# A change to a kernel

A Trainium2 kernel in Tile for eight cores. Each change is traced through the code before it is run; then its result is given, and at the end why.

## The inputs

From the reference program:

~~~python
kernel_name = 'mk_xattn_ffn_d1_seqx_r8_feebc7'
~~~

The reference program's inputs, by name, type and shape, before any split over the cores:

~~~text
x: bfloat16 [64, 128, 128]
ctx_768: bfloat16 [64, 77, 96]
L0_xattn_w_q: bfloat16 [128, 1024]
L0_xattn_w_kv: bfloat16 [96, 2048]
L0_xattn_w_out: bfloat16 [1024, 128]
L0_xattn_b_out: bfloat16 [128]
L0_ffn_router_w: bfloat16 [8, 128]
L0_ffn_w1: bfloat16 [8, 176, 128]
L0_ffn_w2: bfloat16 [8, 128, 176]
L0_ffn_w3: bfloat16 [8, 176, 128]
L0_ffn_sw1: bfloat16 [176, 128]
L0_ffn_sw2: bfloat16 [128, 176]
L0_ffn_sw3: bfloat16 [176, 128]
~~~

## The kernel

This version passes the check below.

~~~python
from contextlib import ExitStack
import concourse.bass as bass
from concourse import mybir
from concourse.masks import make_identity
AF = mybir.ActivationFunctionType
ALU = mybir.AluOpType
F32 = mybir.dt.float32
BF16 = mybir.dt.bfloat16
F16 = mybir.dt.float16
NB = 8
NPAIR = 4
P = 128
NK = 77
NH = 16
EPS = 1e-5
def input_shard_spec():
    ax = ("core_a", "core_b", "hbm")
    return {"x": (ax, None, None), "ctx_768": (ax, None, None)}
def kernel(tc, ins, outs):
    nc = tc.nc
    x, ctx = ins["x"], ins["ctx_768"]
    out = outs[0]
    wq, wkv, wout, bout = (ins["L0_xattn_" + n] for n in ("w_q", "w_kv", "w_out", "b_out"))
    rw, w1, w2, w3, sw1, sw2, sw3 = (
        ins["L0_ffn_" + n] for n in ("router_w", "w1", "w2", "w3", "sw1", "sw2", "sw3")
    )
    ET = mybir.EngineType
    with ExitStack() as st:
        cst = st.enter_context(tc.tile_pool(name="cst", bufs=1))
        wk = st.enter_context(tc.tile_pool(name="wk", bufs=2))
        ps = st.enter_context(tc.tile_pool(name="ps", bufs=4, space=bass.MemoryType.PSUM))
        px = st.enter_context(tc.tile_pool(name="px", bufs=2, space=bass.MemoryType.PSUM))
        pp = st.enter_context(tc.tile_pool(name="pp", bufs=1, space=bass.MemoryType.PSUM))
        st.enter_context(tc.manual_schedule(engines={ET.PE, ET.Activation, ET.DVE, ET.Pool, ET.SP}))
        def bank(dt=F32, pool=px):
            return pool.tile([P, 512 if dt == F32 else 1024], dt, name="bank", tag="bank")
        x_sb = cst.tile([P, NPAIR, 2, P], BF16, name="x_sb")
        xv = x[:, :, :].rearrange("(a h) (q j) f -> a (h q) j f", h=2, j=2)
        nc.sync.dma_start(out=x_sb[:, 0, :, :], in_=xv[0])
        ctx_sb = cst.tile([P, 5, 96], BF16, name="ctx_sb")
        cflat = ctx[:, :, :].rearrange("b k f -> (b k) f")
        nc.scalar.dma_start(out=ctx_sb[:, 0:4, :], in_=cflat[0:512, :].rearrange("(t p) f -> p t f", p=P))
        wkv_sb = cst.tile([96, 2048], BF16, name="wkv_sb")
        nc.scalar.dma_start(out=wkv_sb[:], in_=wkv[:, :])
        nc.sync.dma_start(out=ctx_sb[0:104, 4, :], in_=cflat[512:616, :])
        wq_sb = cst.tile([P, 1024], BF16, name="wq_sb")
        nc.sync.dma_start(out=wq_sb[:], in_=wq[:, :])
        nc.sync.dma_start(out=x_sb[:, 1:4, :, :], in_=xv[1:4].rearrange("a p j f -> p a j f"))
        b_sb = cst.tile([P, P], BF16, name="b_sb")
        nc.sync.dma_start(out=b_sb[:], in_=bout[:].unsqueeze(0).broadcast_to([P, P]))
        wout_sb = cst.tile([P, 8, P], BF16, name="wout_sb")
        nc.sync.dma_start(out=wout_sb[:], in_=wout[:, :].rearrange("(c p) f -> p c f", p=P))
        rw_sb = cst.tile([8, P], BF16, name="rw_sb")
        nc.sync.dma_start(out=rw_sb[:], in_=rw[:, :])
        identb = cst.tile([P, P], BF16, name="identb")
        make_identity(nc, identb[:])
        mhalf = cst.tile([P, 2], F32, name="mhalf")
        nc.gpsimd.memset(mhalf[:], -0.5)
        V = cst.tile([NK, NB, NH, 65], BF16, name="V")
        nc.gpsimd.memset(V[:, :, :, 64:65], 1.0)
        identh = cst.tile([P, P], F16, name="identh")
        nc.vector.tensor_copy(identh[:], identb[:])
        def ln_stats(src, nm):
            stt = wk.tile([P, 2, 6], F32, name="st" + nm)
            mv = wk.tile([P, 2, 2], F32, name="mv" + nm)
            for j in range(2):
                nc.vector.bn_stats(stt[:, j, :], src[:, j, :])
            for j in range(2):
                nc.vector.bn_aggr(mv[:, j, :], stt[:, j, :])
            rs = wk.tile([P, 2], F32, name="rs" + nm)
            nc.gpsimd.tensor_scalar(rs[:], mv[:, :, 1], EPS, None, op0=ALU.add)
            nc.gpsimd.tensor_tensor(rs[:], rs[:], mhalf[:], op=ALU.pow)
            return mv, rs
        def ln_apply(src, dst, mr, eng):
            mv, rs = mr
            for j in range(2):
                eng.tensor_scalar(
                    dst[:, j, :], src[:, j, :], mv[:, j, 0:1], rs[:, j:j + 1], op0=ALU.subtract, op1=ALU.mult
                )
        xb = cst.tile([P, NPAIR, 2, P], F32, name="xb")
        QT = cst.tile([P, 8, NPAIR, 2, P], BF16, name="QT")
        KT = cst.tile([P, 8, 616], BF16, name="KT")
        ctxT = cst.tile([96, 640], BF16, name="ctxT")
        xns, xnTs, lns = {}, {}, {}
        def ctx_transpose():
            pt = bank(BF16)
            for t in range(5):
                n = P if t < 4 else 104
                nc.tensor.transpose(pt[0:96, t * P:t * P + n], ctx_sb[0:n, t, :], identb[0:n, 0:n])
            nc.vector.tensor_copy(ctxT[:, 0:616], pt[0:96, 0:616])
        def p_stats(a):
            lns[a] = ln_stats(x_sb[:, a, :, :], "1")
        def p_apply(a):
            xns[a] = wk.tile([P, 2, P], F16, name="xn")
            ln_apply(x_sb[:, a, :, :], xns[a], lns[a], nc.vector if a == 0 else nc.gpsimd)
        def p_xb(a):
            nc.gpsimd.tensor_tensor(
                xb[:, a, :, :], x_sb[:, a, :, :], b_sb[:].unsqueeze(1).broadcast_to([P, 2, P]), op=ALU.add
            )
        def p_xT(a):
            xnTs[a] = wk.tile([P, 2 * P], F16, name="xnT")
            if a:
                nc.sync.dma_start_transpose(
                    out=xnTs[a][:].rearrange("p (j n) -> p j n", j=2), in_=xns[a][:].rearrange("p j f -> p (j f)")
                )
                return
            pt = bank(F16)
            for j in range(2):
                nc.tensor.transpose(pt[:, j * P:(j + 1) * P], xns[a][:, j, :], identh[:])
            nc.vector.tensor_copy(xnTs[a][:], pt[:, 0:2 * P])
        def p_k(a, c0, n, ev):
            pk = bank()
            for i in range(n):
                c = c0 + i
                nc.tensor.matmul(
                    pk[:, i * 154:(i + 1) * 154], lhsT=wkv_sb[:, c * P:(c + 1) * P],
                    rhs=ctxT[:, a * 154:(a + 1) * 154], start=True, stop=True,
                )
            ev(KT[:, c0:c0 + n, a * 154:(a + 1) * 154], pk[:, 0:n * 154].rearrange("p (c n) -> p c n", c=n))
        def p_q(a, c0, ev):
            pq = bank()
            for i in range(2):
                c = c0 + i
                nc.tensor.matmul(
                    pq[:, i * 256:(i + 1) * 256], lhsT=wq_sb[:, c * P:(c + 1) * P], rhs=xnTs[a][:], start=True, stop=True
                )
            ev(QT[:, c0:c0 + 2, a, :, :].rearrange("p c j n -> p c (j n)"), pq[:].rearrange("p (c n) -> p c n", c=2))
        def p_v(b, g, ev):
            pv = bank()
            nc.tensor.matmul(
                pv[0:NK, :], lhsT=ctxT[:, b * NK:(b + 1) * NK],
                rhs=wkv_sb[:, 1024 + g * 512:1024 + (g + 1) * 512], start=True, stop=True,
            )
            ev(V[:, b, g * 8:(g + 1) * 8, 0:64], pv[0:NK, :].rearrange("p (h d) -> p h d", h=8))
        act, dve = nc.scalar.copy, nc.vector.tensor_copy
        def kv_units(a):
            u = [lambda c0=c0, n=n, e=e: p_k(a, c0, n, e) for c0, n, e in ((0, 3, dve), (3, 3, dve), (6, 2, act))]
            u += [lambda b=b, g=g: p_v(b, g, dve if g else act) for b in (2 * a, 2 * a + 1) for g in range(2)]
            return u
        def q_units(a):
            return [lambda c0=c0: p_q(a, c0, act) for c0 in range(0, 8, 2)]
        wn, wT = {}, {}
        for nm in ("1", "3"):
            wn[nm] = cst.tile([P, 13, P], BF16, name="wn" + nm)
            wT[nm] = cst.tile([P, 13, P], BF16, name="wT" + nm)
        w2n = cst.tile([P, 9, 176], BF16, name="w2n")
        w2p = cst.tile([P, 13, P], BF16, name="w2p")
        nc.gpsimd.memset(w2p[:, 12, 48:128], 0.0)
        w2T = cst.tile([P, 13, P], BF16, name="w2T")
        rwT = cst.tile([P, 8], BF16, name="rwT")
        def load_moe_weights():
            for nm, w, s in (("1", w1, sw1), ("3", w3, sw3)):
                nc.sync.dma_start(
                    out=wn[nm][:, 0:11, :],
                    in_=w[:, :, :].rearrange("e i h -> (e i) h").rearrange("(p t) h -> p t h", t=11),
                )
                nc.sync.dma_start(out=wn[nm][:, 11, :], in_=s[0:128, :])
                nc.sync.dma_start(out=wn[nm][0:48, 12, :], in_=s[128:176, :])
            nc.sync.dma_start(out=w2n[:, 0:8, :], in_=w2[:, :, :].rearrange("e f i -> f e i"))
            nc.sync.dma_start(out=w2n[:, 8, :], in_=sw2[:, :])
        def w13_unit(nm):
            nc.sync.dma_start_transpose(
                out=wT[nm][:, 0:12, :], in_=wn[nm][:, 0:12, :].rearrange("p t h -> p (t h)")
            )
            nc.sync.dma_start_transpose(out=wT[nm][:, 12, 0:48], in_=wn[nm][0:48, 12, :])
        def w2p_unit():
            w2f = w2n[:, 0:8, :].rearrange("f e i -> f (e i)").rearrange("f (m t) -> f t m", t=11)
            nc.gpsimd.tensor_copy(w2p[:, 0:11, :], w2f)
            nc.gpsimd.tensor_copy(w2p[:, 11:13, :].rearrange("f t m -> f (t m)")[:, 0:176], w2n[:, 8, :])
        def w2_unit():
            nc.sync.dma_start_transpose(out=w2T[:, 0:12, :], in_=w2p[:, 0:12, :].rearrange("f t m -> f (t m)"))
            nc.sync.dma_start_transpose(out=w2T[:, 12, :], in_=w2p[:, 12, :])
        def rw_unit():
            pt = bank(BF16)
            nc.tensor.transpose(pt[:, 0:8], rw_sb[:], identb[0:8, 0:8])
            dve(rwT[:], pt[:, 0:8])
        x1 = cst.tile([P, NPAIR, 2, P], F32, name="x1")
        xn2T = cst.tile([P, NPAIR, 2, P], F16, name="xn2T")
        grep = cst.tile([P, NPAIR, 2, 8, 16], BF16, name="grep")
        PTs, ons, onTs, x2s = {}, {}, {}, {}
        def s_unit(b):
            a, half = b // 2, b % 2
            cols = slice(half * 64, half * 64 + 64)
            PT = PTs[b] = wk.tile([NK, 2, 2, 4, P], BF16, name="PT")
            sps = []
            for g in range(2):
                sp = [bank(F32, ps), bank(F32, ps)]
                sps.append(sp)
                for jj in range(4):
                    for par in range(2):
                        c = g * 4 + jj
                        r = par * 64
                        nc.tensor.matmul(
                            sp[par][0:NK, jj * P:(jj + 1) * P].rearrange("p (n j) -> p n j", j=2),
                            lhsT=KT[r:r + 64, c, b * NK:(b + 1) * NK], rhs=QT[r:r + 64, c, a, :, cols].rearrange("p j n -> p n j"),
                            start=True, stop=True,
                        )
            for g in range(2):
                for par in range(2):
                    nc.scalar.activation(
                        PT[:, g, par, :, :], sps[g][par][0:NK, :].rearrange("p (h n) -> p h n", h=4), AF.Exp, scale=0.125
                    )
        def o_unit(b, g):
            if g == 0:
                ons[b] = wk.tile([P, NH, 64], F16, name="on")
            PT, on = PTs[b], ons[b]
            po = pp.tile([P, 2, 512], F32, name="po", tag="po")
            for par in range(2):
                for jj in range(4):
                    nc.tensor.matmul(
                        po[:, par, jj * 65:(jj + 1) * 65], lhsT=PT[:, g, par, jj, :],
                        rhs=V[:, b, g * 8 + 2 * jj + par, :], start=True, stop=True,
                    )
            pov = po[:, :, 0:260].rearrange("p k (j n) -> p k j n", n=65)
            rc = wk.tile([P, 2, 4], F32, name="rc")
            nc.vector.reciprocal(rc[:], pov[:, :, :, 64])
            nc.vector.tensor_tensor(
                on[:, g * 8:(g + 1) * 8, :].rearrange("p (j k) n -> p k j n", k=2), pov[:, :, :, 0:64],
                rc[:].unsqueeze(3).broadcast_to([P, 2, 4, 64]), op=ALU.mult,
            )
        def t_unit(b):
            a, half = b // 2, b % 2
            if half == 0:
                onTs[a] = wk.tile([P, 8, 2 * P], F16, name="onT")
            nc.sync.dma_start_transpose(
                out=onTs[a][:, :, half * P:(half + 1) * P], in_=ons[b][:].rearrange("p h d -> p (h d)")
            )
        def f1_unit(a):
            onT = onTs[a]
            pa = bank()
            for j in range(2):
                for c in range(8):
                    nc.tensor.matmul(
                        pa[:, j * P:(j + 1) * P], lhsT=onT[:, c, j::2], rhs=wout_sb[:, c, :], start=(c == 0), stop=(c == 7)
                    )
            nc.vector.tensor_tensor(
                x1[:, a, :, :], pa[:, 0:2 * P].rearrange("p (j f) -> p j f", j=2), xb[:, a, :, :], op=ALU.add
            )
            mr = ln_stats(x1[:, a, :, :], "2")
            x2s[a] = wk.tile([P, 2, P], F16, name="xn2")
            ln_apply(x1[:, a, :, :], x2s[a], mr, nc.gpsimd)
        def f2_unit(a):
            nc.sync.dma_start_transpose(out=xn2T[:, a, :, :], in_=x2s[a][:].rearrange("p j f -> p (j f)"))
        def f3_unit(a):
            pl = bank()
            for j in range(2):
                nc.tensor.matmul(pl[:, j * 8:(j + 1) * 8], lhsT=xn2T[:, a, j, :], rhs=rwT[:], start=True, stop=True)
            lg = wk.tile([P, 2, 8], F32, name="lg")
            nc.vector.tensor_copy(lg[:], pl[:, 0:16].rearrange("p (j e) -> p j e", j=2))
            m8 = wk.tile([P, 2, 8], F32, name="m8")
            gt = wk.tile([P, 2, 8], F32, name="gt")
            for j in range(2):
                nc.vector.max(m8[:, j, :], lg[:, j, :])
            for j in range(2):
                nc.vector.scalar_tensor_tensor(
                    gt[:, j, :], lg[:, j, :], m8[:, j, 1:2], lg[:, j, :], op0=ALU.is_ge, op1=ALU.mult
                )
            nc.gpsimd.tensor_copy(
                grep[:, a, :, :, :].rearrange("p j e r -> p (j e) r"),
                gt[:].rearrange("p j e -> p (j e)").unsqueeze(2).broadcast_to([P, 16, 16]),
            )
        yo = cst.tile([P, NPAIR, 2, P], BF16, name="yo")
        G = cst.tile([P, 2, 512], BF16, name="G")
        hTs, pys, p3s, ss, sgs = {}, {}, {}, {}, {}
        def g_unit(q):
            pg = bank()
            for i in range(4):
                nc.tensor.matmul(
                    pg[:, i * P:(i + 1) * P], lhsT=grep[:, 2 * q + i // 2, i % 2, :, :].rearrange("p e r -> p (e r)"),
                    rhs=identb[:], start=True, stop=True,
                )
            nc.vector.tensor_copy(G[:, q, :], pg[:])
        def rows(k):
            return P if k < 12 else 48
        turn = [0]
        def mbank():
            turn[0] += 1
            return bank(F32, px if turn[0] % 3 == 0 else ps)
        def h1_unit(q, k):
            n = rows(k)
            p1 = mbank()
            rhs = xn2T[:, 2 * q:2 * q + 2, :, :].rearrange("p a j n -> p (a j n)")
            nc.tensor.matmul(p1[0:n, :], lhsT=wT["1"][:, k, 0:n], rhs=rhs, start=True, stop=True)
            s = ss[q, k] = wk.tile([P, 512], BF16, name="s", bufs=4)
            nc.scalar.activation(s[0:n, :], p1[0:n, :], AF.Silu)
        def h3_unit(q, k):
            n = rows(k)
            p3 = mbank()
            rhs = xn2T[:, 2 * q:2 * q + 2, :, :].rearrange("p a j n -> p (a j n)")
            nc.tensor.matmul(p3[0:n, :], lhsT=wT["3"][:, k, 0:n], rhs=rhs, start=True, stop=True)
            p3s[q, k] = p3
            if k % 3 == 1:
                p3s[q, k] = wk.tile([P, 512], BF16, name="h3s", bufs=3)
                nc.scalar.copy(p3s[q, k][0:n, :], p3[0:n, :])
        def gate_unit(q, k):
            if k >= 11:
                sgs[q, k] = ss[q, k]
                return
            sg = sgs[q, k] = wk.tile([P, 512], BF16, name="sg", bufs=4)
            (nc.vector if k in (4, 8) else nc.gpsimd).tensor_tensor(sg[:], ss[q, k][:], G[:, q, :], op=ALU.mult)
        def mult_unit(q, k):
            n = rows(k)
            if k == 0:
                hTs[q] = wk.tile([P, 13, 512], BF16, name="hT")
            nc.vector.tensor_tensor(hTs[q][0:n, k, :], p3s[q, k][0:n, :], sgs[q, k][0:n, :], op=ALU.mult)
        def y_unit(q, k):
            n = rows(k)
            if (q, k) == (0, 0):
                po = pp.tile([P, 2, 512], F32, name="po", tag="po")
                pys[0], pys[1] = po[:, 0, :], po[:, 1, :]
            for i in range(4):
                nc.tensor.matmul(
                    pys[q][:, i * P:(i + 1) * P], lhsT=hTs[q][0:n, k, i * P:(i + 1) * P], rhs=w2T[0:n, k, :],
                    start=(k == 0 and i == 0), stop=(k == 12 and i == 3), skip_group_check=True,
                )
        def out_unit(a):
            nc.vector.tensor_tensor(
                yo[:, a, :, :].rearrange("p j f -> p (j f)"), pys[a // 2][:, (a % 2) * 256:(a % 2) * 256 + 256],
                x1[:, a, :, :].rearrange("p j f -> p (j f)"), op=ALU.add,
            )
        def run(units):
            for u in units:
                u()
        every = [cst.tile([P, 8, 2, P], BF16, name=f"every{a}") for a in range(NPAIR)]
        ov = out[:, :, :].rearrange("(r a h) (q j) f -> a r (h q) (j f)", r=8, h=2, j=2)
        def send(cc, a):
            inc = cc.remote_dma_broadcast_einops(
                every[a][:], yo[:, a, :, :], remote_sem=cc.sems[a], repeat="R p j f -> S p R j f"
            )
            cc.wait_inc(cc.sems[a], inc, acquire=[every[a][:]])
        def store(a):
            for r0, eng in ((0, nc.sync), (4, nc.sync)):
                eng.dma_start(
                    out=ov[a, r0:r0 + 4].rearrange("r p n -> p r n"),
                    in_=every[a][:, r0:r0 + 4, :, :].rearrange("p r j f -> p r (j f)"),
                )
        p_stats(0)
        ctx_transpose()
        p_apply(0)
        p_stats(1)
        kv = kv_units(0)
        run(kv[0:3])
        p_xT(0)
        p_apply(1)
        p_xT(1)
        run(q_units(0))
        run(kv[3:])
        load_moe_weights()
        for a in range(NPAIR):
            p_xb(a)
        w2p_unit()
        fillers = {}
        for a in range(1, NPAIR):
            u = kv_units(a) + q_units(a)
            fillers[2 * a - 2] = u[0:5]
            fillers[2 * a - 1] = u[5:]
        def slot(b):
            f = list(fillers.get(b, []))
            def fill(n=1):
                for _ in range(n):
                    if f:
                        f.pop(0)()
            s_unit(b)
            if b >= 1:
                o_unit(b - 1, 0)
            fill(2)
            if b >= 1:
                o_unit(b - 1, 1)
                t_unit(b - 1)
            if b == 0:
                rw_unit()
            if b == 1:
                w13_unit("1")
            if b == 2:
                w13_unit("3")
            if b == 4:
                w2_unit()
            if b >= 5 and b % 2 == 1:
                f3_unit((b - 5) // 2)
            fill(2)
            if b % 2 == 0 and b + 2 < NB and b // 2 + 2 < NPAIR:
                p_stats(b // 2 + 2)
                p_apply(b // 2 + 2)
                p_xT(b // 2 + 2)
            fill(1)
            if b >= 3 and b % 2 == 1:
                f1_unit((b - 3) // 2)
                f2_unit((b - 3) // 2)
            fill(9)
        for b in range(NB):
            slot(b)
        o_unit(7, 0)
        g_unit(0)
        o_unit(7, 1)
        t_unit(7)
        side = {
            1: [lambda: f3_unit(2)], 4: [lambda: f1_unit(3), lambda: f2_unit(3)],
            9: [lambda: f3_unit(3)], 12: [lambda: g_unit(1)],
        }
        steps = [(q, k) for q in range(2) for k in range(13)]
        def moe(i0, i1):
            for i in range(i0, i1):
                if i < 26:
                    h1_unit(*steps[i])
                if 2 <= i < 28:
                    h3_unit(*steps[i - 2])
                if 1 <= i < 27:
                    gate_unit(*steps[i - 1])
                if 2 <= i < 28:
                    mult_unit(*steps[i - 2])
                if i >= 4:
                    y_unit(*steps[i - 4])
                    if steps[i - 4][1] == 12:
                        q = steps[i - 4][0]
                        out_unit(2 * q)
                        out_unit(2 * q + 1)
                run(side.get(i, []))
        moe(0, 18)
        with tc.collective(replica_groups=[list(range(8))], shared_outs=[e[:] for e in every], sems=NPAIR) as cc:
            send(cc, 0)
            store(0)
            moe(18, 21)
            send(cc, 1)
            store(1)
            moe(21, 30)
            send(cc, 2)
            store(2)
            send(cc, 3)
            store(3)
~~~

## The check

Each version is built for the chip and then run in the instruction-level simulator with its race detector on. The run must end, and the outputs must be finite and agree with the reference within bounds. A version can fail by a data race, a semaphore race, a deadlock, NaN or inf, wrong values, a read of memory that it has not written, or a refusal by the build. The simulator fills memory that was never written with NaN and refuses most reads of bytes that still belong to an earlier tile. Tile gives a tile its slot at its first write; tiles of one tag take their slots in the order in which the code first writes them, while other ready work may be reordered; a deadlock over slots is found when the kernel is built. The race detector takes semaphore waits and drains, with what follows from them, as order. Queue order serves between TensorE's matmuls and transposes, except in the row-tile case below; on another engine it does not order a compute instruction's write after an earlier compute instruction's read, whatever the distance. It also counts as data races, when nothing orders them, two engines on one PSUM bank and 32-partition quadrant, reads included; two matmuls from different row tiles of one tiling mode into one bank and quadrant; and two Pool instructions in which different Q7 cores both read or both write the same 16 partitions, the cores being counted from each operand's start partition. A wait on an engine's compute instruction covers its earlier compute instructions. Most reads of SBUF or PSUM bytes last written under another tensor's name are refused, padding included.

## Change 1, to the kernel above

~~~diff
--- before.py
+++ after.py
@@ -40,8 +40,8 @@
         ctx_sb = cst.tile([P, 5, 96], BF16, name="ctx_sb")
         cflat = ctx[:, :, :].rearrange("b k f -> (b k) f")
         nc.scalar.dma_start(out=ctx_sb[:, 0:4, :], in_=cflat[0:512, :].rearrange("(t p) f -> p t f", p=P))
-        wkv_sb = cst.tile([96, 2048], BF16, name="wkv_sb")
-        nc.scalar.dma_start(out=wkv_sb[:], in_=wkv[:, :])
+        wkv_sb = cst.tile([P, 2048], BF16, name="wkv_sb")
+        nc.scalar.dma_start(out=wkv_sb[0:96, :], in_=wkv[:, :])
         nc.sync.dma_start(out=ctx_sb[0:104, 4, :], in_=cflat[512:616, :])
         wq_sb = cst.tile([P, 1024], BF16, name="wq_sb")
         nc.sync.dma_start(out=wq_sb[:], in_=wq[:, :])
@@ -56,8 +56,16 @@
         make_identity(nc, identb[:])
         mhalf = cst.tile([P, 2], F32, name="mhalf")
         nc.gpsimd.memset(mhalf[:], -0.5)
-        V = cst.tile([NK, NB, NH, 65], BF16, name="V")
-        nc.gpsimd.memset(V[:, :, :, 64:65], 1.0)
+        V = cst.tile([P, NB, NH, 65], BF16, name="V")
+        PTb = [cst.tile([P, 2, 2, 4, P], BF16, name=f"PT{i}") for i in range(2)]
+        ctxT = cst.tile([P, 640], BF16, name="ctxT")
+        nc.vector.memset(ctxT[96:128, :], 0.0)
+        nc.vector.memset(wkv_sb[96:128, :], 0.0)
+        for t in PTb:
+            nc.vector.memset(t[64:128, :, :, :, :], 0.0)
+        def v_init(b):
+            nc.gpsimd.memset(V[64:128, b, :, :], 0.0)
+            nc.gpsimd.memset(V[0:NK, b, :, 64:65], 1.0)
         identh = cst.tile([P, P], F16, name="identh")
         nc.vector.tensor_copy(identh[:], identb[:])
         def ln_stats(src, nm):
@@ -80,14 +88,13 @@
         xb = cst.tile([P, NPAIR, 2, P], F32, name="xb")
         QT = cst.tile([P, 8, NPAIR, 2, P], BF16, name="QT")
         KT = cst.tile([P, 8, 616], BF16, name="KT")
-        ctxT = cst.tile([96, 640], BF16, name="ctxT")
         xns, xnTs, lns = {}, {}, {}
         def ctx_transpose():
             pt = bank(BF16)
             for t in range(5):
                 n = P if t < 4 else 104
                 nc.tensor.transpose(pt[0:96, t * P:t * P + n], ctx_sb[0:n, t, :], identb[0:n, 0:n])
-            nc.vector.tensor_copy(ctxT[:, 0:616], pt[0:96, 0:616])
+            nc.vector.tensor_copy(ctxT[0:96, 0:616], pt[0:96, 0:616])
         def p_stats(a):
             lns[a] = ln_stats(x_sb[:, a, :, :], "1")
         def p_apply(a):
@@ -181,7 +188,7 @@
         def s_unit(b):
             a, half = b // 2, b % 2
             cols = slice(half * 64, half * 64 + 64)
-            PT = PTs[b] = wk.tile([NK, 2, 2, 4, P], BF16, name="PT")
+            PT = PTs[b] = PTb[b % 2]
             sps = []
             for g in range(2):
                 sp = [bank(F32, ps), bank(F32, ps)]
@@ -198,7 +205,7 @@
             for g in range(2):
                 for par in range(2):
                     nc.scalar.activation(
-                        PT[:, g, par, :, :], sps[g][par][0:NK, :].rearrange("p (h n) -> p h n", h=4), AF.Exp, scale=0.125
+                        PT[0:NK, g, par, :, :], sps[g][par][0:NK, :].rearrange("p (h n) -> p h n", h=4), AF.Exp, scale=0.125
                     )
         def o_unit(b, g):
             if g == 0:
@@ -344,8 +351,10 @@
         p_apply(1)
         p_xT(1)
         run(q_units(0))
+        load_moe_weights()
+        for b in range(NB):
+            v_init(b)
         run(kv[3:])
-        load_moe_weights()
         for a in range(NPAIR):
             p_xb(a)
         w2p_unit()
~~~

### Trace

Step 1. The hunks in order.
- Hunk 1: `wkv_sb` grows from 96 to 128 partitions, and its DMA targets `wkv_sb[0:96, :]`.
- Hunk 2: `V` grows from 77 to 128 partitions. Two permanent tiles `PTb` of [128, 2, 2, 4, 128] appear in `cst`. `ctxT` becomes [128, 640] and is declared earlier. DVE memsets zero rows 96:128 of `ctxT` and `wkv_sb` and rows 64:128 of each `PTb`. The single ones memset of `V` becomes `v_init(b)`, two Pool memsets per b.
- Hunk 3: the old `ctxT` declaration goes, and the copy in `ctx_transpose` writes `ctxT[0:96, 0:616]`.
- Hunk 4: `PT` is `PTb[b % 2]` instead of a rotating `wk` tile.
- Hunk 5: Exp writes `PT[0:NK, ...]`.
- Hunk 6: `load_moe_weights()` moves ahead of `run(kv[3:])`, and the eight `v_init` calls are placed between them.

Step 2. Space. In `cst`, `wkv_sb` stays at 4096 bytes per partition, `V` at 8·16·65·2 = 16640 and `ctxT` at 1280. The two `PT` slots of 2·2·4·128·2 = 4096 bytes leave `wk` and return as two tiles in `cst`. A tile with fewer partitions already reserves its bytes on all partitions, so growth is zero and no sum is needed.

Step 3. `wkv_sb` and `ctxT` as 128-row operands. `p_k` reads `lhsT=wkv_sb[:, c * P:(c + 1) * P]` and `rhs=ctxT[:, a * 154:(a + 1) * 154]`, now K = 128 on both sides. Are rows 96:128 written under those names? `nc.vector.memset(ctxT[96:128, :], 0.0)` and `nc.vector.memset(wkv_sb[96:128, :], 0.0)` come before any `p_k`. Rows 0:96 of `ctxT` come from the copy over columns 0:616; the last trip a = 3 reads columns 462:616. Rows 0:96 of `wkv_sb` come from the DMA. Zero times zero adds nothing to K. Operands start at partition 0 with 128 rows, so the sums are as before, and both inputs are finite.

Step 4. `p_v` with the larger operands. The matmul is `pv[0:NK, :]`, `lhsT=ctxT[:, b * NK:(b + 1) * NK]`, `rhs=wkv_sb[:, 1024 + g * 512:1024 + (g + 1) * 512]`. For b = 0, g = 0 that is K = 128, M = 77, N = 512: legal, one bank, and it writes PSUM rows 0:77.

Step 5. The evacuation in `p_v`: does it still match? The line is `ev(V[:, b, g * 8:(g + 1) * 8, 0:64], pv[0:NK, :].rearrange("p (h d) -> p h d", h=8))`. In the passing code `V` had NK = 77 partitions, so `V[:, b, 0:8, 0:64]` was [77, 8, 64], equal to the source. Now `V = cst.tile([P, NB, NH, 65], ...)`, so the same slice is [128, 8, 64], while `pv[0:NK, :]` still gives [77, 8, 64].

Could a hunk have altered this line? Hunk 3 ends at `def p_apply(a):` and hunk 4 begins at `def s_unit(b):`. `p_v` lies between them, with no hunk over it. The offsets agree: hunk 3 maps line 80 to 88 and removes one line net, leaving a shift of 7, and hunk 4 maps 181 to 188. Nothing between was touched.

Step 6. What the mismatch does. `ev` is `nc.scalar.copy` for g = 0 and `nc.vector.tensor_copy` for g = 1. Output and input differ in partition count, 128 against 77, so the element counts differ as well: 65536 against 39424. The SBUF page of the Trainium skill states that an instruction carries a single `num_active_channels` count, so one copy cannot hold 128 partitions on one side and 77 on the other. An elementwise copy has no meaning for that pair, and the 77-partition source does not broadcast to 128. The builder would have to refuse it at the first `p_v`, which is the first element of `run(kv[3:])`, with b = 0, g = 0 and `act`. This happens while the code is traced, before any simulation. The builder's own shape check is not printed; the conflict in the operands is.

Step 7. If the copy were taken at 128 partitions, what then? Rows 77:128 of `pv` are not written by this matmul, so the copy would read stale or never-written PSUM and overwrite the zeros of `V`. That would fail too, only later. If it were taken at 77, the copy would be right. The verdict therefore leans on the builder comparing shapes.

Step 8. `v_init` on Pool. `nc.gpsimd.memset(V[64:128, b, :, :], 0.0)` starts at partition 64, so its core 0 writes 64:80. `nc.gpsimd.memset(V[0:NK, b, :, 64:65], 1.0)` starts at 0, so its core 4 writes 64:77. The two overlap in the ones column on rows 64:77, written by different cores. The GPSIMD page of the Trainium skill warns that consecutive Pool instructions are not a barrier between cores, so a semaphore wait is needed. Whether Tile puts a wait between two Pool writes is not shown by the printed lines. This stays a possible data race, reached only in the simulator.

Step 9. `PTb` reuse. `s_unit(2)` writes `PTb[0]` rows 0:77 after `o_unit(0, 0)` and `o_unit(0, 1)`, both issued in slot 1, have read it. The tile is the same named one, so Tile sees the write after read from Activation against TensorE. The memset rows 64:128 and Exp rows 0:77 overlap in 64:77; Exp comes later on another engine and is tracked. Rows 77:128 stay zero, because nothing else writes them. Matmuls in `o_unit` read K = 128 from `PT[:, g, par, jj, :]` and `V[:, b, ..., :]`. `V` rows 77:128 are zero for all 65 columns, so the sums would be unchanged.

Step 10. Hunk 6. `load_moe_weights` only issues SP DMAs into `wn` and `w2n`, declared well before. Moving it ahead of `run(kv[3:])` frees and takes no slot, and no consumer precedes it. No cycle forms.

Step 11. Weighing. The mismatch of [128, 8, 64] against [77, 8, 64] in `p_v` is on every schedule and is met while the kernel is built. The Pool pair of step 8 is only possible, and later. The forecast is a refusal by the build at the first `ev` of `p_v`. The remaining doubt is a builder that does not compare partition counts.

Verdict before the run: the build refuses it (chance of passing: 5 in 100).

### Result

The version was refused by the build.

~~~text
AssertionError: tensor_copy partition size mismatch: AP[0] has 128 partitions, AP[1] has 77 partitions
~~~

## Trying a fix

Step 5 found it: AP[0] is `V[:, b, g * 8:(g + 1) * 8, 0:64]` with 128 partitions, AP[1] is `pv[0:NK, :]` with 77. The output needs rows `0:NK`. Step 8's Pool pair, cores 0 and 4 on partitions 64:80, is mended by zeroing on DVE.

~~~diff
--- before.py
+++ after.py
@@ -65,5 +65,5 @@
             nc.vector.memset(t[64:128, :, :, :, :], 0.0)
         def v_init(b):
-            nc.gpsimd.memset(V[64:128, b, :, :], 0.0)
+            nc.vector.memset(V[64:128, b, :, :], 0.0)
             nc.gpsimd.memset(V[0:NK, b, :, 64:65], 1.0)
         identh = cst.tile([P, P], F16, name="identh")
@@ -139,5 +139,5 @@
                 rhs=wkv_sb[:, 1024 + g * 512:1024 + (g + 1) * 512], start=True, stop=True,
             )
-            ev(V[:, b, g * 8:(g + 1) * 8, 0:64], pv[0:NK, :].rearrange("p (h d) -> p h d", h=8))
+            ev(V[0:NK, b, g * 8:(g + 1) * 8, 0:64], pv[0:NK, :].rearrange("p (h d) -> p h d", h=8))
         act, dve = nc.scalar.copy, nc.vector.tensor_copy
         def kv_units(a):
~~~

Both sides of the copy become [77, 8, 64], and rows 77:128 of `V` keep their zeros. The zeros now come from DVE, so no Pool write starts at partition 64; the ones memset and the copies overlap them on 64:77 and follow in program order, which Tile tracks across engines. No tile grows. The remaining risk is a further hidden fault in the 128-row operands or in the moved loads, which looks small. Chance of passing: 85 in 100.

The patched version passed the check.

The pass confirms the narrowed copy, which cures the fault. It does not show that the move of the zero memsets to DVE was needed: that rests on a guess about Tile's unprinted waits. Step 8 found that race only possible. The move gives up Pool as the zeroing engine and makes the ones memset wait across engines. The patched version was not run on a chip.

## Why change 1 failed

The two operands of a copy must have equal partition counts; the rule comes from the message, and the SBUF page of the Trainium skill supports it with the single `num_active_channels`. Before the change, `:` on dim 0 of `V` meant `NK` partitions, so the unsliced output matched `pv[0:NK, :]`. The message says `tensor_copy`, the name of `ev` for g = 1, but the call for b = 0, g = 0, where `ev` is `act`, is traced first and has the same mismatch.

On a chip. The build refuses this version, so no program exists and nothing reaches a chip.

The trace in hindsight. The forecast was right. Step 5 decided it, by comparing the untouched `ev` line with the widened `V`, and the element counts in step 6 recount correctly. Steps 6 and 11 place the refusal at the first `p_v`, with `act`; the message's `tensor_copy` does not speak against that, since a check shared with `nc.scalar.copy` could put it at g = 0.

The builder's comparison was a guess from unprinted code in steps 6 and 7, and the message confirms it. The refusal came before any simulation, and in the patched version the zeros come from DVE, so its pass says nothing of step 8's two Pool memsets overlapping on rows 64:77. Steps 9 and 10 agree with that pass, but step 9's zero rows 77:128 of `V` hold only with the copy narrowed to `0:NK`; the output as change 1 wrote it names those rows in columns 0:64.

To carry over. When a tile's partition count changes, look at each use that takes `:` on dim 0, and check its new count against what the other operands of the same instruction need; for a copy the two counts must be equal.
